# A change to a kernel

A Trainium2 kernel in raw Bass. Each change is traced through the code before it is run; then its result is given, and at the end why.

## The inputs

From the reference program:

~~~python
kernel_name = 'mk_gnn_preln_d2_gnn_r32_004d2e'
~~~

The reference program's inputs, by name, type and shape:

~~~text
x: float32 [3125, 64]
src: int32 [53125]
dst: int32 [53125]
edge_attr_32: float32 [53125, 32]
L0_gnn_w_q: float32 [64, 64]
L0_gnn_w_k: float32 [64, 64]
L0_gnn_w_v: float32 [64, 64]
L0_gnn_w_o: float32 [64, 64]
L0_gnn_ln1_g: float32 [64]
L0_gnn_ln1_b: float32 [64]
L0_gnn_ln2_g: float32 [64]
L0_gnn_ln2_b: float32 [64]
L0_gnn_ff1_w: float32 [64, 256]
L0_gnn_ff1_b: float32 [256]
L0_gnn_ff2_w: float32 [256, 64]
L0_gnn_ff2_b: float32 [64]
L1_gnn_We: float32 [64, 32]
L1_gnn_be: float32 [64]
L1_gnn_W1: float32 [64, 64]
L1_gnn_b1: float32 [64]
L1_gnn_W2: float32 [64, 64]
L1_gnn_b2: float32 [64]
~~~

## The kernel

This version passes the check below. Parts that the changes do not touch are left out, as marked.

~~~python
from contextlib import ExitStack
import concourse.bass as bass
from concourse import mybir
F32 = mybir.dt.float32
BF16 = mybir.dt.bfloat16
I32 = mybir.dt.int32
ALU = mybir.AluOpType
ACT = mybir.ActivationFunctionType
AX = mybir.AxisListType
ET = mybir.EngineType
N, D, H, FF, EC = 3125, 64, 4, 256, 32
E = 53125
HD = D // H
P = 128
NP, NT = 125, 25
TILES = -(-E // P)
G = 8
GROUPS = TILES // G
RING = 4
ROUNDS = GROUPS // RING
ACC_COLS = N + P
VD = D + H
EPS = 1e-5
DEN_EPS = 1e-16
assert TILES % G == 0 and GROUPS % RING == 0 and NP * NT == N
HALVES = [range(0, 13), range(13, NT)]
def blocks_of(size):
    return [(half, range(a, min(a + size, ts.stop))) for half, ts in enumerate(HALVES)
            for a in range(ts.start, ts.stop, size)]
TBLOCKS = blocks_of(4)
QBLOCKS = blocks_of(2)
OBLOCKS = blocks_of(8)
JOBS = {"xnT": TBLOCKS, "qkv": QBLOCKS, "den": blocks_of(NT), "recT": TBLOCKS, "attn": OBLOCKS, "xn2T": TBLOCKS,
        "ff1": [(half, ts, c) for half, ts in TBLOCKS for c in range(2)], "ff2": OBLOCKS,
        "h1T": TBLOCKS, "z1": TBLOCKS, "out": OBLOCKS}
ORDER = [("xnT", 0, "AV"), ("qkv", 0, "AV"), ("xnT", 1, "AV"), ("qkv", 1, "AV"),
# ... lines 37 to 40 left out
def number_jobs():
    table, n, emptied = {}, 0, {"A": 0, "V": 0}
    for name, half, engines in ORDER:
        for k in [k for k, job in enumerate(JOBS[name]) if job[0] == half]:
            engine = engines[k % len(engines)]
            emptied[engine] += 1
            table[name, k] = (n, emptied["A"], emptied["V"], engine)
            n += 1
    return table
NUMBERS = number_jobs()
BY_NUMBER = {v[0]: v for v in NUMBERS.values()}
def jobs_of(name, half, engine="AV"):
    return [(k, job[1:]) for k, job in enumerate(JOBS[name]) if job[0] == half and NUMBERS[name, k][3] in engine]
def last_of(name, half):
    return NUMBERS[name, jobs_of(name, half)[-1][0]]
PIECES = [HALVES[0], range(13, 19), range(19, NT)]
def build(nc, x, srcg, dstT, dstrow, eaT, wqkv, wo, ff1w, ff1b, ff2w, weT, w1T, w2T, cols, rows,
          q_table, kv_table, h_table, rel_table, out):
    with ExitStack() as ctx:
        def sb(name, shape, dt=F32):
            return ctx.enter_context(nc.sbuf_tensor(name, shape, dt))
        def psum(name, shape):
            return ctx.enter_context(nc.psum_tensor(name, shape, F32))
        def sem(name):
            return ctx.enter_context(nc.semaphore(name))
        iota_w = sb("iota_w", [P, P])
        iota_p = sb("iota_p", [P, 1])
        ident = sb("ident", [P, P])
        eps_col = sb("eps_col", [P, 1])
        zeros = sb("zeros", [P, D])
# ... lines 71 to 80 left out
        dstT_i = sb("dstT_i", [P, TILES], I32)
        base_i = sb("base_i", [P, TILES], I32)
        rel = sb("rel", [P, TILES])
        dst_rows = sb("dst_rows", [GROUPS, G, P], I32)
        rel_rows = sb("rel_rows", [GROUPS, G, P], BF16)
# ... lines 86 to 89 left out
        q_sb = sb("q_sb", [NP, NT, D])
        sq = q_sb
        rec_wide = cen
        kv_sb = sb("kv_sb", [NP, NT, 2 * D])
# ... lines 94 to 96 left out
        acc = sb("acc", [P, ACC_COLS])
# ... lines 98 to 114 left out
        ps_node = [psum(f"ps_node{b}", [P, 512]) for b in range(2)]
        banks = [t[:, :] for t in ps_node + ps_edge] + [t[:, a:a + 512] for t in ps_sum for a in (0, 512)]
        positions = ps_node[0][:, 0:P]
        weights = ps_node[1][:, 0:G * H]
        x_landed = [sem(f"x_landed{half}") for half in range(2)]
        weights_landed = sem("weights_landed")
        dst_landed = sem("dst_landed")
        dst_rows_landed = sem("dst_rows_landed")
        rel_stored = sem("rel_stored")
        rel_made = sem("rel_made")
        tables_stored = sem("tables_stored")
        h_stored = sem("h_stored")
        out_stored = sem("out_stored")
        idx_landed = [sem(f"idx_landed{b}") for b in range(RING)]
        kv_landed = [sem(f"kv_landed{b}") for b in range(RING)]
        qwin_landed = [sem(f"qwin_landed{b}") for b in range(RING)]
        drow_landed = [sem(f"drow_landed{b}") for b in range(RING)]
# ... lines 132 to 137 left out
        windows_made = sem("windows_made")
# ... lines 139 to 146 left out
        centred = sem("centred")
# ... lines 148 to 161 left out
        summed = sem("summed")
        added = sem("added")
# ... lines 164 to 167 left out
        summed1 = sem("summed1")
        added1 = sem("added1")
        def rounds(engine, body):
            body(0, True, False)
            with engine.Fori(1, ROUNDS - 1) as r:
                body(r, False, False)
            body(ROUNDS - 1, False, True)
        def by_nodes(engine, dst_rows, src_rows, signal, partitions=(0, 112, NP)):
            for a, b in zip(partitions, partitions[1:]):
                engine.dma_start(dst_rows[a:b], src_rows[a:b]).then_inc(signal, 16)
        def dram_nodes(table, ts):
            return table[0:N, :].rearrange("(p t) d -> p t d", t=NT)[:, ts.start:ts.stop, :]
        def sbuf_nodes(tensor, ts):
            return tensor[:, ts.start:ts.stop, :]
        def by_columns_of(tensor, ts):
            return tensor[0:D, 0:N].rearrange("d (p t) -> d t p", t=NT)[:, ts.start:ts.stop, :]
        def as_columns(bank, ts):
            return bank[0:D, 0:len(ts) * NP].rearrange("d (t p) -> d t p", p=NP)
        def halves_done(half):
            return half + 1
        block = ctx.enter_context(nc.Block())
        @block.sync
        def _(sp):
            for half, ts in enumerate(HALVES):
                by_nodes(sp, sbuf_nodes(x_sb, ts), dram_nodes(x, ts), x_landed[half])
            sp.dma_start(dst_rows[:, :, :], dstrow[:, :, :]).then_inc(dst_rows_landed, 16)
            sp.dma_start(dstT_i[:, :], dstT[:, :]).then_inc(dst_landed, 16)
            sp.dma_start(base_i[:, :], dstT[0:1, :].partition_broadcast(P)).then_inc(dst_landed, 16)
            for b in range(RING):
                sp.dma_start(idx[b][:, :], srcg[b]).then_inc(idx_landed[b], 16)
                sp.dma_start(ea[b][:, :, :], eaT[b]).then_inc(ea_landed[b], 16)
            sp.wait_ge(rel_made, 1)
            sp.dma_start(rel_table[:, :], rel_rows[:, :, :].rearrange("g j e -> g (j e)")).then_inc(rel_stored, 16)
            sp.wait_ge(rel_stored, 16)
            for b in range(RING):
                sp.dma_start(drow[b][:, :], rel_table[b:b + 1, :].partition_broadcast(P)).then_inc(drow_landed[b], 16)
            sp.wait_ge(consts_made, 1)
            sp.dma_start(q_table[N:N + P, :], zeros[:, :]).then_inc(tables_stored, 16)
            for ts in PIECES:
                last_job = max(k for k, (_, us) in enumerate(QBLOCKS) if us.start < ts.stop)
                _, n_act, n_dve, _ = NUMBERS["qkv", last_job]
                sp.wait_ge(emptied_act, n_act)
                sp.wait_ge(emptied_dve, n_dve)
                by_nodes(sp, dram_nodes(q_table, ts), sbuf_nodes(q_sb, ts), tables_stored)
                by_nodes(sp, dram_nodes(kv_table, ts), sbuf_nodes(kv_sb, ts), tables_stored)
            def load_windows(group, b, slot_free):
                _, bases = nc.values_load_multi_w_load_instructions(
                    base_i[0:1, bass.ds(group * G, G)], engines=[ET.SP], min_val=0, max_val=N - 1,
                    skip_runtime_bounds_check_because="dst is a node's number, the first of a tile never padding")
                slot_free()
                for j in range(G):
                    sp.dma_start(qwin[b][:, j, :], q_table[bass.ds(bases[j], P), :]).then_inc(qwin_landed[b], 16)
            sp.wait_ge(tables_stored, 16 * TABLE_DMAS)
            sp.wait_ge(dst_landed, 32)
            for b in range(RING):
                load_windows(b, b, lambda: None)
            def next_inputs(r, first, last):
                if last:
                    return
                for b in range(RING):
# ... lines 228 to 240 left out
            for half, ts in enumerate(HALVES):
                sp.wait_ge(normed, 2 * 3 + halves_done(half))
                by_nodes(sp, dram_nodes(h_table, ts), sbuf_nodes(h_sb, ts), h_stored)
            def next_inputs1(r, first, last):
                if last:
                    return
                for b in range(RING):
                    group = r * RING + b
                    sp.wait_ge(hg_landed[b], 16 * G * (r + 1))
                    sp.dma_start(idx[b][:, :], srcg[bass.ds(group + RING, 1)].rearrange("a p j -> (a p) j")
                                 ).then_inc(idx_landed[b], 16)
                    sp.wait_ge(emb_made, group + 1)
                    sp.dma_start(ea[b][:, :, :], eaT[bass.ds(group + RING, 1)].rearrange("a c j e -> (a c) j e")
                                 ).then_inc(ea_landed[b], 16)
            rounds(sp, next_inputs1)
            for k, (_, ts) in enumerate(OBLOCKS):
                sp.wait_ge(emptied_dve, NUMBERS["out", k][2])
                by_nodes(sp, dram_nodes(out, ts), sbuf_nodes(h_sb, ts), out_stored)
            sp.wait_ge(out_stored, 32 * len(OBLOCKS))
        @block.gpsimd
        def _(pool):
            nc.gpsimd.iota(iota_w[:, :], [[1, P]], base=0, channel_multiplier=0,
                           allow_small_or_imprecise_dtypes=True).then_inc(iotas_made, 1)
            nc.gpsimd.iota(iota_p[:, :], [[0, 1]], base=0, channel_multiplier=1,
                           allow_small_or_imprecise_dtypes=True).then_inc(iotas_made, 1)
            def load(dst, src):
                pool.dma_start(dst, src).then_inc(weights_landed, 16)
            load(cols_sb[:, :], cols[:, :])
            load(wqkv_sb[:, :], wqkv[:, :])
            load(wo_sb[:, :], wo[:, :])
            load(ff1w_sb[:, :], ff1w[:, :])
            load(ff1b_sb[:, :], ff1b[:, :])
            load(ff2w_sb[:, :, :], ff2w[:, :].rearrange("(c p) n -> p c n", p=P))
            load(rows_sb[:, :, :], rows[:, :, :].partition_broadcast(P))
            load(weT_sb[:, :], weT[:, :])
            load(w1T_sb[:, :], w1T[:, :])
            load(w2T_sb[:, :], w2T[:, :])
            pool.wait_ge(iotas_made, 2)
            nc.gpsimd.memset(acc[0:D, :], 0.0).then_inc(acc_cleared, 1)
            pool.wait_ge(acc_cleared, 1)
            nc.gpsimd.memset(acc[D:VD, :], DEN_EPS).then_inc(acc_cleared, 1)
            pool.wait_ge(acc_cleared, 2)
            pool.wait_ge(weights_landed, 16 * WEIGHT_DMAS)
            for half, ts in enumerate(HALVES):
                pool.wait_ge(centred, halves_done(half))
                nc.gpsimd.tensor_tensor(sbuf_nodes(x_sb, ts), sbuf_nodes(x_sb, ts),
                                        rows_sb[0:NP, 0:1, :].to_broadcast([NP, len(ts), D]),
                                        ALU.add).then_inc(x_biased, 1)
            def gather(r, b, table, width, landed):
                for j in range(G):
                    pool.indirect_dma_start(
                        out=kv[b][:, j, 0:width], out_offset=None, in_=table,
                        in_offset=bass.IndirectOffsetOnAxis(ap=idx[b][:, j:j + 1], axis=0)).then_inc(landed[b], 16)
            def gather_kv(r, first, last):
                for b in range(RING):
                    pool.wait_ge(idx_landed[b], 16 * (r + 1))
                    if not first:
                        pool.wait_ge(vals_made, (r - 1) * RING + b + 1)
                    pool.sem_inc(gathers_begun, 1)
                    gather(r, b, kv_table[:, :], 2 * D, kv_landed)
            pool.wait_ge(tables_stored, 16 * TABLE_DMAS)
            rounds(pool, gather_kv)
            def gather_h(r, first, last):
                for b in range(RING):
                    pool.wait_ge(idx_landed[b], 16 * (ROUNDS + r + 1))
                    if not first:
                        pool.wait_ge(message_made, (r - 1) * RING + b + 1)
                    pool.sem_inc(gathers_begun, 1)
                    gather(r, b, h_table[:, :], D, hg_landed)
            pool.wait_ge(x_biased, 2)
            for half, ts in enumerate(HALVES):
                pool.wait_ge(centred, 2 * 2 + halves_done(half))
                nc.gpsimd.tensor_tensor(sbuf_nodes(x1_sb, ts), sbuf_nodes(x1_sb, ts), sbuf_nodes(x_sb, ts),
                                        ALU.add).then_inc(residual_made, 1)
            pool.wait_ge(h_stored, 64)
            rounds(pool, gather_h)
        @block.tensor
        def _(pe):
            def emptied(job):
                _, n_act, n_dve, _ = job
                if n_act:
                    pe.wait_ge(emptied_act, n_act)
                if n_dve:
                    pe.wait_ge(emptied_dve, n_dve)
            def bank_of(name, k):
                n = NUMBERS[name, k][0]
                if n >= len(banks):
                    emptied(BY_NUMBER[n - len(banks)])
                return banks[n % len(banks)]
            def transposes(name, half, source, norm):
                pe.wait_ge(normed, 2 * norm + halves_done(half))
                for k, (ts,) in jobs_of(name, half):
                    bank = bank_of(name, k)
                    for i, t in enumerate(ts):
                        last = nc.tensor.transpose(bank[0:D, i * NP:(i + 1) * NP], source[:, t, :],
                                                   ident[0:NP, 0:NP])
                    last.then_inc(bank_filled, 1)
            def by_columns(name, half, source, weights_sb, width):
                for k, (ts,) in jobs_of(name, half):
                    bank = bank_of(name, k)
                    for i, t in enumerate(ts):
                        last = nc.tensor.matmul(bank[0:NP, i * width:(i + 1) * width],
                                                source[:, t * NP:(t + 1) * NP], weights_sb[:, :],
                                                start=True, stop=True)
                    last.then_inc(bank_filled, 1)
            pe.wait_ge(consts_made, 1)
            pe.wait_ge(weights_landed, 16 * WEIGHT_DMAS)
            for half in range(2):
                transposes("xnT", half, cen, 1)
                emptied(last_of("xnT", half))
                by_columns("qkv", half, xnT, wqkv_sb, 3 * D)
            def expand(r, b, first):
                group = r * RING + b
                pe.wait_ge(spread_made, group + 1)
                pe.wait_ge(qwin_landed[b], 16 * G * (r + 1))
                if not (first and b < 2):
                    pe.wait_ge(prod_made, group - 1)
                for j in range(G):
                    last = nc.tensor.matmul(ps_edge[b % 2][:, j * D:(j + 1) * D], spread[b % 2][:, j, :],
                                            qwin[b][:, j, :], start=True, stop=True)
                last.then_inc(spread_used, 1)
            def edges0(r, first, last_round):
                if first:
                    expand(0, 0, True)
                for b in range(RING):
# ... lines 366 to 368 left out
                    elif not last_round:
                        expand(r + 1, 0, False)
                    pe.wait_ge(vals_made, group + 1)
                    pe.wait_ge(weights_made, group + 1)
                    pe.wait_ge(collect_made, group + 1)
                    if not (first and b < 2):
                        pe.wait_ge(added, G * (group - 1))
                    for j in range(G):
                        last = nc.tensor.matmul(ps_sum[b % 2][0:VD, j * P:(j + 1) * P], vals[b % 2][:, j, :],
                                                collect[b % 2][:, j, :], start=True, stop=True)
                    last.then_inc(summed, 1)
            emptied(last_of("qkv", 1))
            rounds(pe, edges0)
            pe.wait_ge(added, G * GROUPS)
            for half in range(2):
                for k, (ts,) in jobs_of("den", half):
                    bank = bank_of("den", k)
                    for i, t in enumerate(ts):
                        last = nc.tensor.matmul(bank[0:NP, i * H:(i + 1) * H], acc[D:VD, t:N:NT],
                                                ident[D:VD, D:VD], start=True, stop=True)
                    last.then_inc(bank_filled, 1)
            for half in range(2):
                pe.wait_ge(rec_widened, halves_done(half))
                for k, (ts,) in jobs_of("recT", half):
                    bank = bank_of("recT", k)
                    for i, t in enumerate(ts):
                        last = nc.tensor.transpose(bank[0:D, i * NP:(i + 1) * NP],
                                                   rec_wide[:, t, :],
                                                   ident[0:NP, 0:NP])
                    last.then_inc(bank_filled, 1)
            for half in range(2):
                emptied(last_of("recT", half))
                by_columns("attn", half, mT, wo_sb, D)
            def ff1(half):
                for k, (ts, c) in jobs_of("ff1", half):
                    bank = bank_of("ff1", k)
                    emptied(NUMBERS["xn2T", k // 2])
                    nc.tensor.matmul(bank[:, 0:len(ts) * NP], ff1w_sb[:, c * P:(c + 1) * P],
                                     xnT[:, ts.start * NP:ts.stop * NP], start=True, stop=True
                                     ).then_inc(bank_filled, 1)
            def ff2(half):
                emptied(last_of("ff1", half))
                for k, (ts,) in jobs_of("ff2", half):
                    bank = bank_of("ff2", k)
                    for i, t in enumerate(ts):
                        for c in range(2):
                            last = nc.tensor.matmul(bank[0:NP, i * D:(i + 1) * D], ffT[:, c, t * NP:(t + 1) * NP],
                                                    ff2w_sb[:, c, :], start=(c == 0), stop=(c == 1))
                    last.then_inc(bank_filled, 1)
            transposes("xn2T", 0, cen, 2)
            ff1(0)
            transposes("xn2T", 1, cen, 2)
            ff2(0)
            ff1(1)
            ff2(1)
            for half in range(2):
                transposes("h1T", half, h_sb, 3)
            def embed(r, b, first):
                group = r * RING + b
                pe.wait_ge(ea_landed[b], 16 * (r + 1))
                if not (first and b < 2):
                    pe.wait_ge(message_made, group - 1)
                for j in range(G):
                    last = nc.tensor.matmul(ps_edge[b % 2][:, j * D:(j + 1) * D], ea[b][:, j, :],
                                            weT_sb[:, :], start=True, stop=True)
                last.then_inc(emb_made, 1)
            def edges1(r, first, last_round):
                if first:
                    embed(0, 0, True)
                for b in range(RING):
                    group = r * RING + b
                    if b + 1 < RING:
                        embed(r, b + 1, first)
                    elif not last_round:
                        embed(r + 1, 0, False)
                    pe.wait_ge(relu_made, group + 1)
                    pe.wait_ge(collect1_made, group + 1)
                    if not (first and b < 2):
                        pe.wait_ge(added1, G * (group - 1))
                    for j in range(G):
                        last = nc.tensor.matmul(ps_sum[b % 2][0:D, j * P:(j + 1) * P], vals[b % 2][:, j, 0:D],
                                                collect[b % 2][:, j, :], start=True, stop=True)
                    last.then_inc(summed1, 1)
            emptied(last_of("h1T", 1))
            rounds(pe, edges1)
            pe.wait_ge(added1, G * GROUPS)
            for half in range(2):
                for k, (ts,) in jobs_of("z1", half):
                    bank = bank_of("z1", k)
                    nc.tensor.matmul(bank[0:D, 0:len(ts) * NP], w1T_sb[:, :],
                                     by_columns_of(acc, ts), start=True, stop=True).then_inc(bank_filled, 1)
            for half in range(2):
                emptied(last_of("z1", half))
                by_columns("out", half, mT, w2T_sb, D)
        @block.scalar
        def _(act):
            def squares(n, half):
                ts = HALVES[half]
                act.wait_ge(centred, 2 * n + halves_done(half))
                nc.scalar.activation(sbuf_nodes(sq, ts), sbuf_nodes(cen, ts), ACT.Square).then_inc(squared, 1)
            def deviations(n, half):
                ts = HALVES[half]
                act.wait_ge(variance_ready, 2 * n + halves_done(half))
                nc.scalar.activation(stat[:, 3, ts.start:ts.stop], stat[:, 2, ts.start:ts.stop], ACT.Sqrt,
                                     bias=eps_col[0:NP, :], scale=1.0 / D).then_inc(deviation_ready, 1)
            def fetch_sqrt():
                nc.scalar.activation(set_scratch[:, :], eps_col[:, :], ACT.Sqrt)
            def filled(name, k):
                n = NUMBERS[name, k][0]
                act.wait_ge(bank_filled, n + 1)
                return banks[n % len(banks)]
            def scaled_transpose(name, k, ts, g, b):
                bank = filled(name, k)
                nc.scalar.activation(xnT[:, ts.start * NP:ts.stop * NP], bank[0:D, 0:len(ts) * NP],
                                     ACT.Identity, bias=cols_sb[:, b:b + 1], scale=cols_sb[:, g:g + 1]
                                     ).then_inc(emptied_act, 1)
            act.wait_ge(consts_made, 1)
            fetch_sqrt()
            squares(0, 0)
# ... lines 488 to 493 left out
            deviations(1, 1)
            act.wait_ge(weights_landed, 16 * WEIGHT_DMAS)
            for half in range(2):
                for k, (ts,) in jobs_of("xnT", half, "A"):
# ... lines 498 to 504 left out
            def make_spread(r, b, first):
                group = r * RING + b
                act.wait_ge(drow_landed[b], 16 * (r + 1))
                nc.scalar.activation(away[b % 2][:, :], drow[b][:, :], ACT.Abs,
                                     bias=minus_p[:, :]).then_inc(away_made, 1)
                if not (first and b < 2):
                    act.wait_ge(spread_used, group - 1)
                act.wait_ge(away_made, group + 1)
                nc.scalar.activation(spread[b % 2][:, :, :].rearrange("p j e -> p (j e)"), away[b % 2][:, :], ACT.Relu,
                                     bias=1.0, scale=-1.0).then_inc(spread_made, 1)
            def exps(r, first, last):
                if first:
                    make_spread(0, 0, True)
                for b in range(RING):
# ... lines 519 to 521 left out
                    elif not last:
                        make_spread(r + 1, 0, False)
                    act.wait_ge(alpha_made, group + 1)
                    if not (first and b == 0):
                        act.wait_ge(vals_made, group)
                    nc.scalar.activation(weights, alpha[b % 2][:, :], ACT.Exp).then_inc(exp_made, 1)
                    if not (first and b < 2):
                        act.wait_ge(summed, group - 1)
                    nc.scalar.activation(vals[b % 2][:, :, D:VD],
                                         alpha[b % 2][:, :].rearrange("p (j h) -> p j h", h=H),
                                         ACT.Exp).then_inc(weights_made, 1)
            act.wait_ge(emptied_act, last_of("qkv", 1)[1])
            act.wait_ge(emptied_dve, last_of("qkv", 1)[2])
            rounds(act, exps)
            def relu_of(k, ts, c):
                bank = filled("ff1", k)
                nc.scalar.activation(ffT[:, c, ts.start * NP:ts.stop * NP], bank[:, 0:len(ts) * NP], ACT.Relu,
                                     bias=ff1b_sb[:, c:c + 1]).then_inc(emptied_act, 1)
            fetch_sqrt()
            for half, ts in enumerate(HALVES):
                act.wait_ge(emptied_dve, last_of("den", half)[2])
                nc.scalar.activation(sbuf_nodes(rec_wide, ts).rearrange("p t (h c) -> p t h c", c=HD),
                                     sbuf_nodes(rec, ts).unsqueeze(3).to_broadcast([NP, len(ts), H, HD]),
# ... lines 545 to 569 left out
                                         ).then_inc(emptied_act, 1)
            def relus(r, first, last):
                for b in range(RING):
                    group = r * RING + b
                    act.wait_ge(message_made, group + 1)
                    if not (first and b < 2):
                        act.wait_ge(summed1, group - 1)
                    nc.scalar.activation(vals[b % 2][:, :, 0:D], prod[b % 2][:, :, :],
                                         ACT.Relu).then_inc(relu_made, 1)
            rounds(act, relus)
            for half in range(2):
                for k, (ts,) in jobs_of("z1", half, "A"):
                    bank = filled("z1", k)
# ... lines 583 to 585 left out
        def _(dve):
            done = [0]
            def link(ins):
                done[0] += 1
                ins.then_inc(dve_chain, 1)
                dve.wait_ge(dve_chain, done[0])
# ... lines 592 to 597 left out
            def over_features(column, ts):
                return stat[:, column, ts.start:ts.stop].unsqueeze(2).to_broadcast([NP, len(ts), D])
            def norm_centre(half, source):
                ts = HALVES[half]
                link(nc.vector.tensor_reduce(stat[:, 0, ts.start:ts.stop], sbuf_nodes(source, ts), AX.X, ALU.add))
                nc.vector.scalar_tensor_tensor(sbuf_nodes(cen, ts), over_features(0, ts), -1.0 / D,
                                               sbuf_nodes(source, ts), ALU.mult, ALU.add).then_inc(centred, 1)
            def norm_variance(n, half):
                ts = HALVES[half]
                dve.wait_ge(squared, 2 * n + halves_done(half))
                nc.vector.tensor_reduce(stat[:, 2, ts.start:ts.stop], sbuf_nodes(sq, ts), AX.X,
                                        ALU.add).then_inc(variance_ready, 1)
            def norm_scale(n, half, result, op0, scalar):
                ts = HALVES[half]
                dve.wait_ge(deviation_ready, 2 * n + halves_done(half))
                link(nc.vector.reciprocal(stat[:, 4, ts.start:ts.stop], stat[:, 3, ts.start:ts.stop]))
                nc.vector.scalar_tensor_tensor(sbuf_nodes(result, ts), sbuf_nodes(cen, ts), scalar,
                                               over_features(4, ts), op0, ALU.mult).then_inc(normed, 1)
            def filled(name, k):
                n = NUMBERS[name, k][0]
                dve.wait_ge(bank_filled, n + 1)
                return banks[n % len(banks)]
            dve.wait_ge(dst_rows_landed, 16)
            nc.vector.tensor_tensor(rel_rows[:, :, :], dst_rows[:, :, :],
                                    dst_rows[:, :, 0:1].to_broadcast([GROUPS, G, P]), ALU.subtract
                                    ).then_inc(rel_made, 1)
            dve.wait_ge(x_landed[0], 32)
            norm_centre(0, x_sb)
            dve.wait_ge(x_landed[1], 32)
            norm_centre(1, x_sb)
            norm_variance(0, 0)
            norm_variance(0, 1)
# ... lines 630 to 633 left out
            norm_variance(1, 0)
            dve.wait_ge(normed, 2)
            norm_centre(1, h_sb)
            norm_scale(1, 0, cen, ALU.mult, 1.0)
            norm_variance(1, 1)
            norm_scale(1, 1, cen, ALU.mult, 1.0)
            dve.wait_ge(dst_landed, 32)
            nc.vector.tensor_tensor(rel[:, :], dstT_i[:, :], base_i[:, :], ALU.subtract).then_inc(windows_made, 1)
            dve.wait_ge(weights_landed, 16 * WEIGHT_DMAS)
            def scaled_transposes(name, half, g, b):
                for k, (ts,) in jobs_of(name, half, "V"):
                    bank = filled(name, k)
                    nc.vector.tensor_scalar(xnT[:, ts.start * NP:ts.stop * NP], bank[0:D, 0:len(ts) * NP],
                                            cols_sb[:, g:g + 1], cols_sb[:, b:b + 1], ALU.mult, ALU.add
                                            ).then_inc(emptied_dve, 1)
            for half in range(2):
                scaled_transposes("xnT", half, 0, 1)
                for k, (ts,) in jobs_of("qkv", half, "V"):
                    bank = filled("qkv", k)
                    view = bank[0:NP, 0:len(ts) * 3 * D].rearrange("p (t c) -> p t c", c=3 * D)
                    nc.vector.tensor_scalar(sbuf_nodes(q_sb, ts), view[:, :, 0:D], HD ** -0.5, None, ALU.mult)
                    nc.vector.tensor_copy(sbuf_nodes(kv_sb, ts), view[:, :, D:3 * D]).then_inc(emptied_dve, 1)
            dve.wait_ge(emptied_act, last_of("qkv", 1)[1])
            dve.wait_ge(emptied_dve, last_of("qkv", 1)[2])
            dve.wait_ge(windows_made, 1)
            link(nc.vector.tensor_copy(positions, iota_w[:, :]))
            def make_collect(r, b, first, used, made):
                group = r * RING + b
                if not (first and b < 2):
                    dve.wait_ge(used, group - 1)
                nc.vector.tensor_tensor(collect[b % 2][:, :, :],
                                        positions.unsqueeze(1).to_broadcast([P, G, P]),
                                        rel[:, bass.ds(group * G, G)].unsqueeze(2).to_broadcast([P, G, P]),
                                        ALU.is_equal).then_inc(made, 1)
            def add_windows(group, b, rows, was_summed, was_added, none_before):
                _, bases = nc.values_load_multi_w_load_instructions(
                    base_i[0:1, bass.ds(group * G, G)], engines=[ET.DVE], min_val=0, max_val=N - 1,
                    skip_runtime_bounds_check_because="dst is a node's number, the first of a tile never padding")
                dve.wait_ge(was_summed, group + 1)
                for j in range(G):
                    if not (none_before and j == 0):
                        dve.wait_ge(was_added, group * G + j)
                    window = acc[0:rows, bass.ds(bases[j], P)]
                    nc.vector.tensor_tensor(window, window, ps_sum[b % 2][0:rows, j * P:(j + 1) * P],
                                            ALU.add).then_inc(was_added, 1)
            def edges0(r, first, last_round):
                for b in range(RING):
# ... lines 681 to 687 left out
                    dve.wait_ge(prod_made, group + 1)
                    if not (first and b < 2):
                        dve.wait_ge(weights_made, group - 1)
                    nc.vector.tensor_reduce(alpha[b % 2][:, :],
                                            prod[b % 2][:, :, :].rearrange("p j (h c) -> p (j h) c", c=HD),
                                            AX.X, ALU.add).then_inc(alpha_made, 1)
                    last_group = last_round and b == RING - 1
                    if not (first and b == 0 or last_group):
                        add_windows(group - 1, (b - 1) % 2, VD, summed, added, first and b == 1)
                    dve.wait_ge(exp_made, group + 1)
                    if not (first and b < 2):
                        dve.wait_ge(summed, group - 1)
                    nc.vector.tensor_tensor(vals[b % 2][:, :, 0:D].rearrange("p j (h c) -> p j h c", c=HD),
                                            kv[b][:, :, D:2 * D].rearrange("p j (h c) -> p j h c", c=HD),
                                            weights.rearrange("p (j h) -> p j h", h=H).unsqueeze(3)
                                            .to_broadcast([P, G, H, HD]),
                                            ALU.mult).then_inc(vals_made, 1)
                    if last_group:
                        add_windows(group - 1, (b - 1) % 2, VD, summed, added, False)
            dve.wait_ge(acc_cleared, 2)
            rounds(dve, edges0)
            add_windows(GROUPS - 1, (RING - 1) % 2, VD, summed, added, False)
            for half in range(2):
                for k, (ts,) in jobs_of("den", half, "V"):
                    bank = filled("den", k)
                    nc.vector.reciprocal(sbuf_nodes(rec, ts),
                                         bank[0:NP, 0:len(ts) * H].rearrange("p (t h) -> p t h", h=H)
                                         ).then_inc(emptied_dve, 1)
            dve.wait_ge(added, G * GROUPS)
            for half in range(2):
                for k, (ts,) in jobs_of("recT", half, "V"):
# ... lines 719 to 722 left out
            def add_banks(name, half, result, other):
                for k, (ts,) in jobs_of(name, half, "V"):
                    bank = filled(name, k)
                    nc.vector.tensor_tensor(sbuf_nodes(result, ts),
                                            bank[0:NP, 0:len(ts) * D].rearrange("p (t d) -> p t d", d=D),
                                            sbuf_nodes(other, ts), ALU.add).then_inc(emptied_dve, 1)
            def relus_of(half):
                for k, (ts, c) in jobs_of("ff1", half, "V"):
                    bank = filled("ff1", k)
                    nc.vector.tensor_scalar(ffT[:, c, ts.start * NP:ts.stop * NP], bank[:, 0:len(ts) * NP],
                                            ff1b_sb[:, c:c + 1], 0.0, ALU.add, ALU.max).then_inc(emptied_dve, 1)
# ... lines 734 to 758 left out
            for half in range(2):
                for k, (ts,) in jobs_of("h1T", half, "V"):
                    bank = filled("h1T", k)
                    nc.vector.tensor_copy(by_columns_of(acc, ts), as_columns(bank, ts)).then_inc(emptied_dve, 1)
            dve.wait_ge(centred, 8)
            nc.vector.tensor_tensor(x_sb[:, :, :], x_sb[:, :, :], rows_sb[0:NP, 1:2, :].to_broadcast([NP, NT, D]),
                                    ALU.add).then_inc(b2_added, 1)
            dve.wait_ge(emptied_act, last_of("h1T", 1)[1])
            dve.wait_ge(emptied_dve, last_of("h1T", 1)[2])
            link(nc.vector.tensor_copy(positions, iota_w[:, :]))
            def edges1(r, first, last_round):
                for b in range(RING):
                    group = r * RING + b
# ... lines 772 to 783 left out
            for half in range(2):
                for k, (ts,) in jobs_of("z1", half, "V"):
                    bank = filled("z1", k)
                    nc.vector.tensor_scalar(mT[:, ts.start * NP:ts.stop * NP], bank[0:D, 0:len(ts) * NP],
                                            cols_sb[:, 4:5], 0.0, ALU.add, ALU.max).then_inc(emptied_dve, 1)
            dve.wait_ge(b2_added, 1)
            for half in range(2):
                add_banks("out", half, h_sb, x_sb)
WEIGHT_DMAS = 10
TABLE_DMAS = 1 + 4 * len(PIECES)
def kernel(**inputs):
    import numpy as _np
    import concourse.bacc as _bacc
    from concourse import mybir as _mybir
    from concourse.bass_utils import run_bass_kernel_spmd as _run
    a = {k: _np.asarray(v) for k, v in inputs.items()}
    edges = TILES * P
    def padded(v, fill):
        return _np.concatenate([v, _np.full((edges - E,) + v.shape[1:], fill, v.dtype)])
    src, dst = padded(a["src"], 0), padded(a["dst"], -1)
    edge_attr = padded(a["edge_attr_32"], 0)
    wqkv = _np.concatenate([a["L0_gnn_w_q"], a["L0_gnn_w_k"], a["L0_gnn_w_v"]], axis=1)
    laid = {
        "x": a["x"],
        "srcg": src.reshape(GROUPS, G, P).transpose(0, 2, 1),
        "dstT": dst.reshape(TILES, P).T,
        "dstrow": dst.reshape(GROUPS, G, P),
        "eaT": _np.concatenate([edge_attr.reshape(GROUPS, G, P, EC).transpose(0, 3, 1, 2),
                                _np.ones((GROUPS, 1, G, P), edge_attr.dtype)], axis=1),
        "wqkv": wqkv,
        "wo": a["L0_gnn_w_o"],
        "ff1w": a["L0_gnn_ff1_w"], "ff1b": a["L0_gnn_ff1_b"].reshape(2, P).T, "ff2w": a["L0_gnn_ff2_w"],
        "weT": _np.concatenate([a["L1_gnn_We"].T, a["L1_gnn_be"][None]]),
        "w1T": a["L1_gnn_W1"].T, "w2T": a["L1_gnn_W2"].T,
        "cols": _np.stack([a["L0_gnn_ln1_g"], a["L0_gnn_ln1_b"], a["L0_gnn_ln2_g"], a["L0_gnn_ln2_b"],
                           a["L1_gnn_b1"]], axis=1),
        "rows": _np.stack([a["L0_gnn_ff2_b"], a["L1_gnn_b2"]])[None],
    }
    nc = _bacc.Bacc("TRN2", target_bir_lowering=False, num_devices=1)
    arrays, args = {}, []
    for name, v in laid.items():
        v = _np.ascontiguousarray(v)
        arrays[f"in_{name}"] = v
        args.append(nc.dram_tensor(f"in_{name}", v.shape, _mybir.dt.from_np(v.dtype), kind="ExternalInput").ap())
    f32 = _mybir.dt.float32
    tables = [nc.dram_tensor("q_table", (ACC_COLS, D), f32, kind="Internal").ap(),
              nc.dram_tensor("kv_table", (N, 2 * D), f32, kind="Internal").ap(),
              nc.dram_tensor("h_table", (N, D), f32, kind="Internal").ap(),
              nc.dram_tensor("rel_table", (GROUPS, G * P), _mybir.dt.bfloat16, kind="Internal").ap()]
    out = nc.dram_tensor("out_0", (N, D), f32, kind="ExternalOutput").ap()
    build(nc, *args, *tables, out)
    r = _run(nc, [arrays], core_ids=[0])
    return r.results[0]["out_0"]
~~~

## The check

Each version is built for the chip and then run in the instruction-level simulator with its race detector on. The run must end, and the outputs must be finite and agree with the reference within bounds. A version can fail by a data race, a semaphore race, a deadlock, NaN or inf, wrong values, a read of memory that it has not written, or a refusal by the build. The simulator fills memory that was never written with NaN and refuses most reads of bytes that still belong to an earlier tile.

## Change 1, to the kernel above

~~~diff
--- before.py
+++ after.py
@@ -16,12 +16,15 @@
 TILES = -(-E // P)
 G = 8
 GROUPS = TILES // G
+PART = 4
+PARTS = G // PART
 RING = 4
 ROUNDS = GROUPS // RING
 ACC_COLS = N + P
 VD = D + H
 EPS = 1e-5
 DEN_EPS = 1e-16
+WARM = (4, 3, 2, 3, 0)
 assert TILES % G == 0 and GROUPS % RING == 0 and NP * NT == N
 HALVES = [range(0, 13), range(13, NT)]
 def blocks_of(size):
@@ -122,7 +125,8 @@
         dst_rows_landed = sem("dst_rows_landed")
         rel_stored = sem("rel_stored")
         rel_made = sem("rel_made")
-        tables_stored = sem("tables_stored")
+        kv_stored = sem("kv_stored")
+        q_stored = sem("q_stored")
         h_stored = sem("h_stored")
         out_stored = sem("out_stored")
         idx_landed = [sem(f"idx_landed{b}") for b in range(RING)]
@@ -202,14 +206,14 @@
             for b in range(RING):
                 sp.dma_start(drow[b][:, :], rel_table[b:b + 1, :].partition_broadcast(P)).then_inc(drow_landed[b], 16)
             sp.wait_ge(consts_made, 1)
-            sp.dma_start(q_table[N:N + P, :], zeros[:, :]).then_inc(tables_stored, 16)
+            sp.dma_start(q_table[N:N + P, :], zeros[:, :]).then_inc(q_stored, 16)
             for ts in PIECES:
                 last_job = max(k for k, (_, us) in enumerate(QBLOCKS) if us.start < ts.stop)
                 _, n_act, n_dve, _ = NUMBERS["qkv", last_job]
                 sp.wait_ge(emptied_act, n_act)
                 sp.wait_ge(emptied_dve, n_dve)
-                by_nodes(sp, dram_nodes(q_table, ts), sbuf_nodes(q_sb, ts), tables_stored)
-                by_nodes(sp, dram_nodes(kv_table, ts), sbuf_nodes(kv_sb, ts), tables_stored)
+                by_nodes(sp, dram_nodes(kv_table, ts), sbuf_nodes(kv_sb, ts), kv_stored)
+                by_nodes(sp, dram_nodes(q_table, ts), sbuf_nodes(q_sb, ts), q_stored)
             def load_windows(group, b, slot_free):
                 _, bases = nc.values_load_multi_w_load_instructions(
                     base_i[0:1, bass.ds(group * G, G)], engines=[ET.SP], min_val=0, max_val=N - 1,
@@ -217,7 +221,7 @@
                 slot_free()
                 for j in range(G):
                     sp.dma_start(qwin[b][:, j, :], q_table[bass.ds(bases[j], P), :]).then_inc(qwin_landed[b], 16)
-            sp.wait_ge(tables_stored, 16 * TABLE_DMAS)
+            sp.wait_ge(q_stored, 16 * (1 + 2 * len(PIECES)))
             sp.wait_ge(dst_landed, 32)
             for b in range(RING):
                 load_windows(b, b, lambda: None)
@@ -298,7 +302,7 @@
                         pool.wait_ge(vals_made, (r - 1) * RING + b + 1)
                     pool.sem_inc(gathers_begun, 1)
                     gather(r, b, kv_table[:, :], 2 * D, kv_landed)
-            pool.wait_ge(tables_stored, 16 * TABLE_DMAS)
+            pool.wait_ge(kv_stored, 16 * 2 * len(PIECES))
             rounds(pool, gather_kv)
             def gather_h(r, first, last):
                 for b in range(RING):
@@ -316,6 +320,10 @@
             rounds(pool, gather_h)
         @block.tensor
         def _(pe):
+            def keep_warm(products):
+                for _ in range(products):
+                    nc.tensor.matmul(ps_node[1][:, :], ident[:, :],
+                                     iota_w[:, :].unsqueeze(1).to_broadcast([P, 4, P]), start=True, stop=True)
             def emptied(job):
                 _, n_act, n_dve, _ = job
                 if n_act:
@@ -345,6 +353,8 @@
                     last.then_inc(bank_filled, 1)
             pe.wait_ge(consts_made, 1)
             pe.wait_ge(weights_landed, 16 * WEIGHT_DMAS)
+            pe.wait_ge(centred, 3)
+            keep_warm(WARM[0])
             for half in range(2):
                 transposes("xnT", half, cen, 1)
                 emptied(last_of("xnT", half))
@@ -376,16 +386,18 @@
                     for j in range(G):
                         last = nc.tensor.matmul(ps_sum[b % 2][0:VD, j * P:(j + 1) * P], vals[b % 2][:, j, :],
                                                 collect[b % 2][:, j, :], start=True, stop=True)
-                    last.then_inc(summed, 1)
+                        if j % PART == PART - 1:
+                            last.then_inc(summed, 1)
             emptied(last_of("qkv", 1))
             rounds(pe, edges0)
+            keep_warm(WARM[1])
             pe.wait_ge(added, G * GROUPS)
             for half in range(2):
                 for k, (ts,) in jobs_of("den", half):
                     bank = bank_of("den", k)
                     for i, t in enumerate(ts):
-                        last = nc.tensor.matmul(bank[0:NP, i * H:(i + 1) * H], acc[D:VD, t:N:NT],
-                                                ident[D:VD, D:VD], start=True, stop=True)
+                        last = nc.tensor.transpose(bank[0:NP, i * H:(i + 1) * H], acc[D:VD, t:N:NT],
+                                                   ident[D:VD, D:VD])
                     last.then_inc(bank_filled, 1)
             for half in range(2):
                 pe.wait_ge(rec_widened, halves_done(half))
@@ -415,6 +427,7 @@
                             last = nc.tensor.matmul(bank[0:NP, i * D:(i + 1) * D], ffT[:, c, t * NP:(t + 1) * NP],
                                                     ff2w_sb[:, c, :], start=(c == 0), stop=(c == 1))
                     last.then_inc(bank_filled, 1)
+            keep_warm(WARM[4])
             transposes("xn2T", 0, cen, 2)
             ff1(0)
             transposes("xn2T", 1, cen, 2)
@@ -441,6 +454,8 @@
                         embed(r, b + 1, first)
                     elif not last_round:
                         embed(r + 1, 0, False)
+                    if last_round and b == RING - 1:
+                        keep_warm(WARM[2])
                     pe.wait_ge(relu_made, group + 1)
                     pe.wait_ge(collect1_made, group + 1)
                     if not (first and b < 2):
@@ -448,9 +463,11 @@
                     for j in range(G):
                         last = nc.tensor.matmul(ps_sum[b % 2][0:D, j * P:(j + 1) * P], vals[b % 2][:, j, 0:D],
                                                 collect[b % 2][:, j, :], start=True, stop=True)
-                    last.then_inc(summed1, 1)
+                        if j % PART == PART - 1:
+                            last.then_inc(summed1, 1)
             emptied(last_of("h1T", 1))
             rounds(pe, edges1)
+            keep_warm(WARM[3])
             pe.wait_ge(added1, G * GROUPS)
             for half in range(2):
                 for k, (ts,) in jobs_of("z1", half):
@@ -526,7 +543,7 @@
                         act.wait_ge(vals_made, group)
                     nc.scalar.activation(weights, alpha[b % 2][:, :], ACT.Exp).then_inc(exp_made, 1)
                     if not (first and b < 2):
-                        act.wait_ge(summed, group - 1)
+                        act.wait_ge(summed, PARTS * (group - 1))
                     nc.scalar.activation(vals[b % 2][:, :, D:VD],
                                          alpha[b % 2][:, :].rearrange("p (j h) -> p j h", h=H),
                                          ACT.Exp).then_inc(weights_made, 1)
@@ -573,7 +590,7 @@
                     group = r * RING + b
                     act.wait_ge(message_made, group + 1)
                     if not (first and b < 2):
-                        act.wait_ge(summed1, group - 1)
+                        act.wait_ge(summed1, PARTS * (group - 1))
                     nc.scalar.activation(vals[b % 2][:, :, 0:D], prod[b % 2][:, :, :],
                                          ACT.Relu).then_inc(relu_made, 1)
             rounds(act, relus)
@@ -617,10 +634,6 @@
                 n = NUMBERS[name, k][0]
                 dve.wait_ge(bank_filled, n + 1)
                 return banks[n % len(banks)]
-            dve.wait_ge(dst_rows_landed, 16)
-            nc.vector.tensor_tensor(rel_rows[:, :, :], dst_rows[:, :, :],
-                                    dst_rows[:, :, 0:1].to_broadcast([GROUPS, G, P]), ALU.subtract
-                                    ).then_inc(rel_made, 1)
             dve.wait_ge(x_landed[0], 32)
             norm_centre(0, x_sb)
             dve.wait_ge(x_landed[1], 32)
@@ -637,8 +650,6 @@
             norm_scale(1, 0, cen, ALU.mult, 1.0)
             norm_variance(1, 1)
             norm_scale(1, 1, cen, ALU.mult, 1.0)
-            dve.wait_ge(dst_landed, 32)
-            nc.vector.tensor_tensor(rel[:, :], dstT_i[:, :], base_i[:, :], ALU.subtract).then_inc(windows_made, 1)
             dve.wait_ge(weights_landed, 16 * WEIGHT_DMAS)
             def scaled_transposes(name, half, g, b):
                 for k, (ts,) in jobs_of(name, half, "V"):
@@ -648,11 +659,18 @@
                                             ).then_inc(emptied_dve, 1)
             for half in range(2):
                 scaled_transposes("xnT", half, 0, 1)
+                if half == 0:
+                    dve.wait_ge(dst_rows_landed, 16)
+                    nc.vector.tensor_tensor(rel_rows[:, :, :], dst_rows[:, :, :],
+                                            dst_rows[:, :, 0:1].to_broadcast([GROUPS, G, P]), ALU.subtract
+                                            ).then_inc(rel_made, 1)
                 for k, (ts,) in jobs_of("qkv", half, "V"):
                     bank = filled("qkv", k)
                     view = bank[0:NP, 0:len(ts) * 3 * D].rearrange("p (t c) -> p t c", c=3 * D)
                     nc.vector.tensor_scalar(sbuf_nodes(q_sb, ts), view[:, :, 0:D], HD ** -0.5, None, ALU.mult)
                     nc.vector.tensor_copy(sbuf_nodes(kv_sb, ts), view[:, :, D:3 * D]).then_inc(emptied_dve, 1)
+            dve.wait_ge(dst_landed, 32)
+            nc.vector.tensor_tensor(rel[:, :], dstT_i[:, :], base_i[:, :], ALU.subtract).then_inc(windows_made, 1)
             dve.wait_ge(emptied_act, last_of("qkv", 1)[1])
             dve.wait_ge(emptied_dve, last_of("qkv", 1)[2])
             dve.wait_ge(windows_made, 1)
@@ -660,7 +678,7 @@
             def make_collect(r, b, first, used, made):
                 group = r * RING + b
                 if not (first and b < 2):
-                    dve.wait_ge(used, group - 1)
+                    dve.wait_ge(used, PARTS * (group - 1))
                 nc.vector.tensor_tensor(collect[b % 2][:, :, :],
                                         positions.unsqueeze(1).to_broadcast([P, G, P]),
                                         rel[:, bass.ds(group * G, G)].unsqueeze(2).to_broadcast([P, G, P]),
@@ -669,8 +687,9 @@
                 _, bases = nc.values_load_multi_w_load_instructions(
                     base_i[0:1, bass.ds(group * G, G)], engines=[ET.DVE], min_val=0, max_val=N - 1,
                     skip_runtime_bounds_check_because="dst is a node's number, the first of a tile never padding")
-                dve.wait_ge(was_summed, group + 1)
                 for j in range(G):
+                    if j % PART == 0:
+                        dve.wait_ge(was_summed, PARTS * group + j // PART + 1)
                     if not (none_before and j == 0):
                         dve.wait_ge(was_added, group * G + j)
                     window = acc[0:rows, bass.ds(bases[j], P)]
@@ -691,19 +710,16 @@
                     nc.vector.tensor_reduce(alpha[b % 2][:, :],
                                             prod[b % 2][:, :, :].rearrange("p j (h c) -> p (j h) c", c=HD),
                                             AX.X, ALU.add).then_inc(alpha_made, 1)
-                    last_group = last_round and b == RING - 1
-                    if not (first and b == 0 or last_group):
-                        add_windows(group - 1, (b - 1) % 2, VD, summed, added, first and b == 1)
                     dve.wait_ge(exp_made, group + 1)
                     if not (first and b < 2):
-                        dve.wait_ge(summed, group - 1)
+                        dve.wait_ge(summed, PARTS * (group - 1))
                     nc.vector.tensor_tensor(vals[b % 2][:, :, 0:D].rearrange("p j (h c) -> p j h c", c=HD),
                                             kv[b][:, :, D:2 * D].rearrange("p j (h c) -> p j h c", c=HD),
                                             weights.rearrange("p (j h) -> p j h", h=H).unsqueeze(3)
                                             .to_broadcast([P, G, H, HD]),
                                             ALU.mult).then_inc(vals_made, 1)
-                    if last_group:
-                        add_windows(group - 1, (b - 1) % 2, VD, summed, added, False)
+                    if not (first and b == 0):
+                        add_windows(group - 1, (b - 1) % 2, VD, summed, added, first and b == 1)
             dve.wait_ge(acc_cleared, 2)
             rounds(dve, edges0)
             add_windows(GROUPS - 1, (RING - 1) % 2, VD, summed, added, False)
@@ -790,7 +806,6 @@
             for half in range(2):
                 add_banks("out", half, h_sb, x_sb)
 WEIGHT_DMAS = 10
-TABLE_DMAS = 1 + 4 * len(PIECES)
 def kernel(**inputs):
     import numpy as _np
     import concourse.bacc as _bacc
~~~

### Trace

**Step 1. The diff, in order.**
- Constants: PART=4, PARTS=2, WARM=(4,3,2,3,0).
- Semaphore `tables_stored` is split into `kv_stored` and `q_stored`. SP stores kv before q in each piece. SP waits for q only, gpsimd for kv only.
- `keep_warm` is new: fp32 products into all of `ps_node[1]`, reading `ident` and `iota_w`. There is also a new PE wait on `centred` >= 3.
- PE increments `summed`/`summed1` twice per group. All printed waits on them are rescaled.
- The "den" matmul becomes a transpose.
- The `rel_rows` and `rel` subtractions move later on DVE.
- In DVE `edges0`, `add_windows(group - 1)` always follows the vals product.
- `TABLE_DMAS` is removed.

**Step 2. Store counts.** `by_nodes` cuts at (0, 112, NP), so it makes 2 DMAs per call. With 3 pieces, kv gets 6 DMAs = 96, and the wait is `16 * 2 * len(PIECES)` = 96. q gets 1 + 6 = 7 DMAs = 112, and the wait is 16 * (1 + 6) = 112. The old total was 13 = 1 + 4*3, which agrees. Each wait asks for the full sum, so no partial increment of another DMA can meet it.

**Step 3. Does either reader now miss a store?** Of the q and kv tables, gpsimd gathers only from `kv_table`. SP reads windows only from `q_table`, and the padding rows N..N+127 count in `q_stored`. What of the later write to `sq = q_sb` by ACT squares? It follows edges0, whose `expand` waits on `qwin_landed`; those DMAs were issued after SP saw q_stored = 112. Reads of `kv_sb` are finished before any gather, so before any later work that depends on `kv_landed`. Lines 94 to 96 and 98 to 114 are left out, and no printed name aliases a ring buffer to `q_sb` or `kv_sb`. Closed as far as printed.

**Step 4. The moved `rel_rows`.** SP blocks at `sp.wait_ge(rel_made, 1)`. The increment now comes after `scaled_transposes("xnT", 0)` on DVE. That needs bank_filled from PE, hence normed, weights and centred. x, dst_rows, dstT and base loads are issued by SP before this wait, and weights come from gpsimd. Nothing needed by DVE up to that point comes from SP afterwards. `drow` is read only in `make_spread` after `drow_landed`. There is no cycle.

**Step 5. The moved `rel`.** It waits for `dst_landed` 32, increments `windows_made`, and `dve.wait_ge(windows_made, 1)` still stands before the positions copy and all `make_collect` calls. The same-engine read after write is therefore fenced by a semaphore.

**Step 6. `centred` >= 3.** Norm 0 gives 2, and the first centring of norm 1 gives 3. The DVE chain to it uses ACT squares and deviations, not PE. The first `norm_centre` of norm 1 is in lines 630 to 633, left out; the printed `norm_centre(1, h_sb)` and gpsimd's wait for 2*2+1 in norm 2 imply it exists. No block arises.

**Step 7. `keep_warm` operands.** Output is [128, 512] fp32 = 2048 bytes, one bank. The stationary operand is 128x128 and the moving one is [128, 4, 128] = 512 columns with a zero step. The z1 product likewise pairs a 2-D output with a 3-D moving operand. `ident` and `iota_w` are unchanged later. `consts_made` precedes; its producer is in left-out lines, and SP and PE both use it as cover for the constants. Values are small and finite.

**Step 8. Who else owns `ps_node[1]`?** At WARM[0] no job has run. Job 1 overwrites it later on PE, and the Trainium skill's TensorE page says matmuls start and complete in program order, so bank_filled >= 2 implies the warm products are finished.
At WARM[1], `weights = ps_node[1][:, 0:G*H]` is the danger: ACT writes it and DVE reads it. PE passed `vals_made` >= 52 and `weights_made` >= 52 for group 51. The DVE read of `weights` is the instruction that increments vals_made, and the ACT write precedes exp_made. Both are complete. The remaining DVE work, add_windows(50) and (51), reads `ps_sum`. No collision.
At WARM[2] and WARM[3], the h1T jobs were emptied before the rounds, and the printed layer 1 uses `positions` in `ps_node[0]`, another bank. Lines 772 to 783 are left out. z1 follows on PE itself. WARM[4] is 0 products.

**Step 9. Different row tiles in one bank?** The den transpose sits at partitions 64..67 while keep_warm spans the full array. xnT has 7 jobs and qkv 13, numbered 0..19. If den comes next (ORDER partly left out), its numbers 20 and 21 use banks 4 and 5, in `ps_sum[0]`, not bank 1. PE also waits `added` 416 first, so DVE has left `ps_sum`.

**Step 10. Half-group sums.** TILES = 416, GROUPS = 52. For group g, PE increments to 2g+1 after j=3 and 2g+2 after j=7. DVE waits 2g+1 before j=0 and 2g+2 before j=4. Group 0: 1, 2. Group 26: 53, 54. Group 51: 103, 104. Does DVE read a bank that PE is writing? 4 windows x 128 columns = 512, so j 0..3 fill the first bank of `ps_sum` and j 4..7 the second. The split falls on the bank boundary, and the next use of the buffer waits `added` >= 8(g-1), where g-2 was the last user.
Reuse waits: collect, vals and the ACT part use 2(g-1), which is all of group g-2. At g=2 this is 2, both halves of group 0. Correct, also in `relus`.

**Step 11. The new DVE order.** Iteration g: alpha, `exp_made` g+1, `summed` 2(g-1), vals, then add_windows(g-1) waits for 2g.
- g=0: no add.
- g=1: vals(1), then add(0) with none_before. Sum 0 on PE needs expand(1), which needs spread 1 and qwin, then vals_made 1. Available.
- g=2: the vals wait summed 2 is met already. Add(1) needs sum 1; PE waits vals 2 and expand(2) with `prod_made` >= 1. Available.
- g=51: add(50) uses buffer (3-1)%2 = 0, and the final add(51) uses buffer 1. Sum 51 waits `added` >= 400 = 8*50, which is reached by add(49) in iteration 50.
In the loop at b=0, group-1 is odd and (b-1)%2 = 1 matches. The deferral never holds back something PE needs sooner. Lines 681 to 687 (prod, probably collect) are left out, and are not altered.

**Step 12. Neighbour hazards.** add_windows formerly separated the alpha reduce from vals. vals reads `kv` and `weights`, not alpha, and waits `exp_made`. Read-modify-write of overlapping acc windows stays chained: j waits `added` >= 8(g-1)+j for group g-1. Every window after the first has it.

**Step 13. The den transpose.** In [4, 125] at partition 64 with step 25; identity `ident[D:VD, D:VD]` is the 4x4 diagonal block at the same start; out [125, 4] fp32. Output dtype equals input dtype, which the Trainium skill's PSUM page asks of transposes; 4-byte elements avoid the two-slot pairing. The result is acc's denominators, the same as the old product. A 4-row input is unusual, but no rule found forbids it.

**Step 14. Weighing.** No fault follows from the printed lines. The riskiest new access is keep_warm(WARM[1]) over `weights`, closed by `pe.wait_ge(vals_made, group + 1)`; next is the early half read of `ps_sum`, closed by PART matching the bank. Residual doubt lies in left-out waits and the small transpose. The forecast is a pass.

Verdict before the run: it passes the check (chance of passing: 88 in 100).

### Result

The version passed the check.

## Why change 1 passed

A near version failed with a data race:

~~~text
PsumBankConflict: PSUM bank conflict (core 0): DVE READ(ps_sum0) and the earlier PE WRITE(ps_sum0) both use PSUM bank 2, partitions 0-31, and nothing orders them: the earlier instruction is PE instruction #74 and engine DVE is only synchronized with PE instructions through #72.
Prior Instruction I-1854 :  PE Matmult out=[dt.float32@ps_sum0_set+384:[[1024, 68], [1, 128]]] in=[dt.float32@collect0_set+384:[[1024, 128], [1, 128]], dt.float32@vals0_set+204:[[544, 128], [1, 68]]] start_tensor_calc=True stop_tensor_calc=True tile_size=(128, 128) tile_position=(0, 0)  update:S[summed]++1
[cut]
~~~

From that version to this one:

~~~diff
--- before.py
+++ after.py
@@ -17,5 +17,5 @@
 G = 8
 GROUPS = TILES // G
-PART = 2
+PART = 4
 PARTS = G // PART
 RING = 4
~~~

The place most easily broken is the early half read in `add_windows`. Each `ps_sum` window is `P` = 128 fp32 columns, so four fill 512 columns, one 2 KiB bank; windows 0-3 lie in one bank and 4-7 in the next. PE now increments `summed` at `if j % PART == PART - 1`, and DVE waits for `PARTS * group + j // PART + 1` before windows 0 and 4. With `PART = 4`, group 0 gives 1 and 2: DVE starts on a bank only after PE's last product in it.

The near version had `PART = 2`, so increments fell after j = 1, 3, 5 and 7. DVE could read windows 0-1 while PE still wrote windows 2-3. The message shows this: the write at `ps_sum0_set+384` is window 3 (3 * 128), PE instruction #74, while DVE is synchronized through #72, likely window 1. The bytes differ but the bank is the same, and that is what the checker refuses. The original kernel was protected by one increment after all eight products.

The rule is in the message and in the Trainium skill's PSUM page: two engines must be kept apart by bank and quadrant, not by address. Reuse is safe through `added, G * (group - 1)`.

The trace in hindsight. The forecast was right. Step 10 decided it: "j 0..3 fill the first bank of `ps_sum` and j 4..7 the second", with 1, 2, then 53, 54, then 103, 104 for groups 0, 26 and 51; all recount correctly. Steps 3, 6, 7, 8, 9 and 11 leaned partly on left-out lines: aliases, a norm centring, the constants, the layer 1 loop, `ORDER` and the prod lines. The simulator pass settles their doubts for this check, along with the four-row transpose in step 13, which the build accepted. On a chip both remain not run.

To carry over. When one completion signal over several matmuls is split so that another engine can start early, check that each signal falls after the producer's last write to a whole PSUM bank; disjoint columns in one bank are not enough.
